# A change to a kernel

A Trainium2 kernel in Tile for eight cores. Each change is traced through the code before it is run; then its result is given, and at the end why.

## The inputs

From the reference program:

~~~python
kernel_name = 'mk_adj_ffn_d1_adj_r2_de0d4d'
~~~

The reference program's inputs, by name, type and shape, before any split over the cores:

~~~text
x: bfloat16 [4096, 128]
adj: bfloat16 [4096, 4096]
L0_gnn_neigh_W: bfloat16 [128, 128]
L0_gnn_lin_W: bfloat16 [128, 256]
L0_ffn_ln1_w: bfloat16 [128]
L0_ffn_ln2_w: bfloat16 [128]
L0_ffn_wq: bfloat16 [128, 128]
L0_ffn_wk: bfloat16 [64, 128]
L0_ffn_wv: bfloat16 [64, 128]
L0_ffn_wo: bfloat16 [128, 128]
L0_ffn_router_w: bfloat16 [8, 128]
L0_ffn_w1: bfloat16 [8, 341, 128]
L0_ffn_w2: bfloat16 [8, 128, 341]
L0_ffn_w3: bfloat16 [8, 341, 128]
~~~

## The kernel

This version passes the check below. Parts that the changes do not touch are left out, as marked.

~~~python
import numpy as np
from contextlib import ExitStack
import concourse.bass as bass
import concourse.tile as tile
from concourse import mybir
from concourse.masks import make_identity
BF = mybir.dt.bfloat16
F32 = mybir.dt.float32
FR = mybir.dt.float32r
I32 = mybir.dt.int32
ACTF = mybir.ActivationFunctionType
OP = mybir.AluOpType
AX = mybir.AxisListType
N = 4096
C = 128
NT = 512
HD = 32
NE = 8
HID = 341
GROUPS = [list(range(8))]
SUB = [(0, 114), (114, 114), (228, 113)]
def input_shard_spec():
    return {}
def _tables():
# ... lines 25 to 29 left out
    for r in range(8):
        cs[r, :, 0, :] = np.tile(cos[r::8].T, (4, 1))
        cs[r, :, 1, :] = np.tile(sin[r::8].T, (4, 1))
# ... lines 33 to 39 left out
def kernel(tc, ins, outs):
# ... lines 41 to 47 left out
    def rsqrt(pool, v, n, tag):
        it = pool.tile([128, n], I32, tag=tag + "i", name=tag + "i")
        y = pool.tile([128, n], F32, tag=tag + "y", name=tag + "y")
        h = pool.tile([128, n], F32, tag=tag + "h", name=tag + "h")
        t = pool.tile([128, n], F32, tag=tag + "t", name=tag + "t")
# ... lines 53 to 56 left out
        for _ in range(2):
# ... lines 58 to 62 left out
            eng.scalar_tensor_tensor(y[:], t[:], 1.5, y[:], op0=OP.add, op1=OP.mult)
        return y
    with ExitStack() as es:
        cp = es.enter_context(tc.sbuf_pool(name="const", bufs=1))
        wk_ = es.enter_context(tc.sbuf_pool(name="work", bufs=2))
        ident = cp.tile([128, 128], BF, name="ident")
        ident32 = cp.tile([128, 128], F32, name="ident32")
        maskf = cp.tile([128, 17], F32, name="maskf")
        ln1 = cp.tile([128, 1], BF, name="ln1")
        ln2 = cp.tile([128, 1], BF, name="ln2")
        ln1f = cp.tile([128, 1], F32, name="ln1f")
        ln2f = cp.tile([128, 1], F32, name="ln2f")
        W1T = cp.tile([128, NE * HID + 1], BF, name="W1T")
        W3T = cp.tile([128, NE * HID + 1], BF, name="W3T")
        W2T = cp.tile([114, 24, C], BF, name="W2T")
        WoA = cp.tile([64, 4, 130], F32, name="WoA")
        RwT = cp.tile([128, 8], F32, name="RwT")
        Qst = cp.tile([97, 4, NT + 48], FR, name="Qst")
        snd = [cp.tile([128, 384], FR, name=f"snd{i}") for i in range(2)]
        x1 = cp.tile([128, 4, C], F32, name="x1")
        xnr = cp.tile([128, 4, C], F32, name="xnr")
        KG = [cp.tile([128, 8, 384], FR, name="KG0"), None]
        gp = tc.sbuf_pool(name="gnnB", bufs=1)
        gpe = gp.__enter__()
        ga = tc.sbuf_pool(name="gnnA", bufs=1, side="right")
        gae = ga.__enter__()
        nw = gpe.tile([128, C], BF, name="nw")
        lw = gpe.tile([128, 2 * C], BF, name="lw")
        wq = gpe.tile([128, C], BF, name="wq")
        wkv = gpe.tile([128, C], BF, name="wkv")
        wo = gpe.tile([128, C], BF, name="wo")
        rw = gpe.tile([8, C], BF, name="rw")
        xo = gpe.tile([128, 4, C], BF, name="xo")
        WqT = gpe.tile([128, 2, C], FR, name="WqT")
        WkT = gpe.tile([128, 2, C], FR, name="WkT")
        WvT = gpe.tile([128, C], FR, name="WvT")
        L1T = gpe.tile([128, C], F32, name="L1T")
        L2T = gpe.tile([128, C], F32, name="L2T")
        nwc = gpe.tile([128, C], F32, name="nwc")
        MM = gpe.tile([128, 129], F32, name="MM")
        cs = gpe.tile([128, 2, NT], F32, name="cs")
        w1n = gpe.tile([128, 22, C], BF, name="w1n")
        w3n = gpe.tile([128, 22, C], BF, name="w3n")
        w2n = gpe.tile([128, NE, HID + 1], BF, name="w2n")
        xzf = gpe.tile([128, 4, C], F32, name="xzf")
        fo = gpe.tile([128, 4, C], F32, name="fo")
        foS = gpe.tile([128, 4, C], FR, name="foS")
        foT = gpe.tile([128, 4, C], F32, name="foT")
        fA = gae.tile([128, 32, C], FR, name="fA")
        adj_t = [gae.tile([128, N], BF, name=f"adj{b}") for b in range(4)]
# ... lines 113 to 117 left out
        def load_adj(b):
            for hf in range(2):
                nc.sync.dma_start(
                    out=adj_t[b][:, 2048 * hf:2048 * hf + 2048],
                    in_=adjv[bass.ds(pid, 1), b, :, 2048 * hf:2048 * hf + 2048].rearrange("o p j -> (o p) j"))
# ... lines 123 to 128 left out
        nc.scalar.dma_start(out=ln2[:], in_=ins["L0_ffn_ln2_w"].rearrange("(p o) -> p o", o=1))
        make_identity(nc, ident[:])
        nc.gpsimd.memset(foS[:, :, 127:128].bitcast(F32), 1.0)
        gate = gpe.tile([1, 4], F32, name="gate")
        nwl = gpe.tile([128, 1], F32, name="nwl")
        nc.gpsimd.tensor_copy(nwl[:], nw[:, 127:128])
        nc.gpsimd.tensor_scalar(nwc[:], nw[:], nwl[:, 0:1], 0.0, op0=OP.subtract, op1=OP.add)
        nc.gpsimd.tensor_copy(MM[:, 128:129], ident[:, 127:128])
        nc.gpsimd.memset(Qst[:, :, NT:].bitcast(F32), 0.0)
        chk = cp.tile([128, 20], F32, name="chk")
        ones1 = cp.tile([128, 1], F32, name="ones1")
        flag = cp.tile([1, 1], I32, name="flag")
        nc.gpsimd.memset(ones1[:], 1.0)
        nc.gpsimd.tensor_copy(ident32[:], ident[:])
        nc.gpsimd.memset(WoA[:], 0.0)
        nc.gpsimd.memset(WoA[32:33, :, 128:129], 1.0)
        nc.gpsimd.memset(w2n[:, :, HID:HID + 1], 0.0)
        nc.gpsimd.memset(W1T[:, NE * HID:], 0.0)
        nc.gpsimd.memset(W3T[:, NE * HID:], 0.0)
        st = gpe.tile([128, 4, 6], F32, name="st")
        for b in range(4):
            nc.vector.bn_stats(st[:, b, :], xo[:, b, :])
        me, mo, ve, vo = st[:, :, 1], st[:, :, 4], st[:, :, 2], st[:, :, 5]
        dm = gpe.tile([128, 4], F32, name="dm")
        mean = gpe.tile([128, 4], F32, name="mean")
        var = gpe.tile([128, 4], F32, name="var")
        nc.vector.tensor_tensor(dm[:], me, mo, op=OP.subtract)
        nc.vector.tensor_tensor(var[:], ve, vo, op=OP.add)
        nc.vector.tensor_tensor(mean[:], me, mo, op=OP.add)
# ... lines 158 to 182 left out
        for b in range(4):
            nc.vector.tensor_scalar(fo[:, b, :], xo[:, b, :], mean[:, b:b + 1], rs[:, b:b + 1],
                                    op0=OP.subtract, op1=OP.mult)
        nc.gpsimd.tensor_copy(ln1f[:], ln1[:])
        nc.gpsimd.tensor_copy(ln2f[:], ln2[:])
        pp = tc.psum_pool(name="psA", bufs=2)
        ppe = pp.__enter__()
        def bank():
            return ppe.tile([128, 512], F32, tag="mi", name="mi", bufs=3)
        def trbank():
            return ppe.tile([128, 1024], BF, tag="tr", name="tr", bufs=3)
        ats = {}
        nev = [0]
        def T(P, g, i):
            if i == 0:
                ats[P, g] = gae.tile([128, 8, 2, 128], FR, tag="at", name="at", bufs=5)
            at = ats[P, g]
            pt = trbank()
            av = adj_t[2 * P + i][:].rearrange("t (b p r) -> t r b p", b=4, r=8)
            for m in range(8):
                k = 8 * g + m
                nc.tensor.transpose(pt[:, 128 * m:128 * m + 128], av[:, k // 4, k % 4, :], ident[:])
            src = pt[:].rearrange("p (a b) -> p a b", a=8)
            if P == 0 and nev[0] % 2 == 1:
                nc.vector.tensor_copy(at[:, :, i, :], src)
            else:
                nc.scalar.copy(at[:, :, i, :], src)
            nev[0] += 1
        pAs = {}
        def M(P, g):
            if g == 0:
                pAs[P] = ppe.tile([128, 512], F32, tag="A", name="pA", bufs=2)
            at = ats.pop((P, g))
            for m in range(8):
                k = 8 * g + m
                nc.tensor.matmul(pAs[P][:, 0:256], lhsT=fA[:, k, :], rhs=at[:, m].rearrange("p i t -> p (i t)"),
                                 start=(k == 0), stop=(k == 31))
        def smalls1():
            p = trbank()
            nc.tensor.transpose(p[:, 0:128], lw[:, 0:128], ident[:])
            nc.tensor.transpose(p[:, 128:256], lw[:, 128:256], ident[:])
            nc.scalar.copy(L1T[:], p[:, 0:128])
            nc.scalar.copy(L2T[:], p[:, 128:256])
            pm = bank()
            nc.tensor.matmul(pm[:, 0:128], lhsT=nwc[:], rhs=L2T[:], start=True, stop=True)
            nc.scalar.copy(MM[:, 0:128], pm[:, 0:128])
        def smalls2():
# ... lines 230 to 243 left out
            for o in range(2):
                nc.scalar.copy(WvT[:, 64 * o:64 * o + 64], p[:, 192:256])
        def smalls3():
            p = trbank()
            nc.tensor.transpose(p[:, 0:128], wo[:], ident[:])
            nc.tensor.transpose(p[0:128, 128:136], rw[:], ident[0:8, 0:8])
            for h in range(4):
                nc.scalar.copy(WoA[0:32, h, 0:128], p[32 * h:32 * h + 32, 0:128])
            nc.scalar.copy(RwT[:], p[:, 128:136])
        def ownf1():
            p = bank()
            for b in range(4):
                nc.tensor.transpose(p[:, 128 * b:128 * b + 128], fo[:, b, :], ident32[:])
            nc.scalar.copy(foT[:].rearrange("p b c -> p (b c)"), p[:])
        def ownf2():
            pz = bank()
            for b in range(4):
                nc.tensor.matmul(pz[:, 128 * b:128 * b + 128], lhsT=foT[:, b, :], rhs=L1T[:], start=True, stop=True)
            nc.vector.tensor_tensor(xzf[:].rearrange("p b c -> p (b c)"), xo[:].rearrange("p b c -> p (b c)"), pz[:], op=OP.add)
        ATs = {}
        def evac_A(P):
            ATs[P] = wk_.tile([128, 2, 128], F32, tag="AT", name="AT")
            nc.vector.tensor_copy(ATs[P][:].rearrange("p i t -> p (i t)"), pAs.pop(P)[:, 0:256])
        def chain(P, qfirst):
            bs = (2 * P, 2 * P + 1)
            AT = ATs[P]
# ... lines 270 to 273 left out
            rd = wk_.tile([128, 2], F32, tag="rd", name="rd")
            nc.vector.tensor_scalar(rd[:], pzv[:, :, 128], 1.0, None, op0=OP.add)
            nc.vector.reciprocal(rd[:], rd[:])
            s6 = wk_.tile([128, 2, 6], F32, tag="s6", name="s6")
            mv = wk_.tile([128, 2, 2], F32, tag="mv", name="mv")
            va = wk_.tile([128, 2, 2], F32, tag="va", name="va")
# ... lines 280 to 288 left out
            hb = wk_.tile([128, 2, C], F32, tag="hb", name="hb")
# ... lines 290 to 297 left out
            hT = wk_.tile([128, 2, 256], FR, tag="hT", name="hT")
# ... lines 299 to 301 left out
            def proj(dst, w):
                for l in range(2):
                    nc.tensor.matmul(dst, lhsT=w, rhs=hT[:, l, :], start=(l == 0), stop=(l == 1))
            yield
            tb = slice(256 * P, 256 * P + 256)
            def kpart():
# ... lines 308 to 315 left out
                t1 = wk_.tile([128, 256], F32, tag="t1", name="t1", bufs=1)
                t2 = wk_.tile([128, 256], F32, tag="t2", name="t2", bufs=1)
# ... lines 318 to 323 left out
                for g in range(2):
                    ls = slice(64 * g + 32, 64 * g + 64)
                    nc.vector.tensor_tensor(sd[ls], t1[ls], sd[ls].bitcast(F32), op=OP.subtract)
            def qpart():
                pq = bank()
# ... lines 329 to 331 left out
                q1 = wk_.tile([128, 256], F32, tag="q1", name="q1", bufs=1)
                q2 = wk_.tile([128, 256], F32, tag="q2", name="q2", bufs=1)
                qh = wk_.tile([128, 256], FR, tag="qh", name="qh", bufs=1)
                nc.vector.tensor_tensor(q1[:], pqv[:, 0, :], cs[:, 0, tb], op=OP.mult)
                nc.vector.tensor_tensor(q2[:], pqv[:, 1, :], cs[:, 1, tb], op=OP.mult)
                nc.vector.tensor_tensor(q1[:], q1[:], q2[:], op=OP.add)
                nc.vector.tensor_copy(qh[:], q1[:])
                for h in range(4):
                    hs = slice(32 * h, 32 * h + 32)
                    nc.vector.tensor_tensor(Qst[64:96, h, tb], q1[hs, :], qh[hs, :].bitcast(F32), op=OP.subtract)
                    nc.scalar.copy(Qst[0:32, h, tb], qh[hs, :].bitcast(F32))
                    nc.gpsimd.tensor_copy(Qst[32:64, h, tb], qh[hs, :].bitcast(F32))
            for f in ((qpart, kpart) if qfirst else (kpart, qpart)):
                f()
                yield
        wprep = []
        for (t, TT) in ((w1n, W1T), (w3n, W3T)):
            for g in range(3):
                def f(t=t, TT=TT, g=g):
                    nk = min(8, 22 - 8 * g)
                    pw = trbank()
                    for m in range(nk):
                        nc.tensor.transpose(pw[:, 124 * m:124 * m + 124], t[0:124, 8 * g + m, :], ident[0:124, 0:124])
                    dst = TT[:, 0:NE * HID].rearrange("c (p k) -> c k p", k=22)[:, 8 * g:8 * g + nk, :]
                    nc.scalar.copy(dst, pw[:, 0:124 * nk].rearrange("c (k p) -> c k p", p=124))
                wprep.append(f)
        for g in range(3):
            def f(g=g):
                pw = trbank()
                for m in range(8):
                    u = 8 * g + m
                    e, j = divmod(u, 3)
                    o, n = SUB[j]
                    nc.tensor.transpose(pw[0:114, 128 * m:128 * m + 128], w2n[:, e, o:o + 114], ident[:])
                nc.scalar.copy(W2T[:, 8 * g:8 * g + 8, :].rearrange("p a b -> p (a b)"), pw[0:114, :])
            wprep.append(f)
        def gather(i):
            with tc.collective(replica_groups=GROUPS, shared_outs=[KG[i][:]], sems=1) as cc:
                (recv,) = cc.sems
                inc = cc.remote_dma_broadcast_einops(KG[i][:], snd[i][:], remote_sem=recv,
                                                     repeat="R p f -> S p R f")
                cc.wait_inc(recv, inc, acquire=[KG[i][:]])
        man = tc.manual_schedule(engines={mybir.EngineType.PE})
        man.__enter__()
# ... lines 376 to 389 left out
        T(1, 1, 0)
        ch = chain(0, False)
        next(ch)
        T(1, 2, 0)
        T(1, 3, 0)
# ... lines 395 to 397 left out
        T(1, 2, 1)
        M(1, 1)
        T(1, 3, 1)
        next(ch)
        M(1, 2)
        next(ch)
        M(1, 3)
        evac_A(1)
        gather(0)
        ga.__exit__(None, None, None)
        ap_ = es.enter_context(tc.sbuf_pool(name="att", bufs=1, side="right", reuse_waits="tile"))
        KG[1] = ap_.tile([128, 8, 384], FR, name="KG1")
        Vst = ap_.tile([128, 32, 2, 64], FR, name="Vst")
        KV = ap_.tile([97, 2, 32, 128], FR, name="KV")
        VR = ap_.tile([128, 32, 128], BF, name="VR")
        nc.gpsimd.memset(Vst[:, :, :, 32:64].bitcast(F32), 1.0)
        def relayout(i, c0, c1, e0, e1):
            for g in range(2):
                src = KG[i][:, :, 0:256].rearrange("p r (c i) -> p c r i", i=16)
                kd = KV[:, g, 16 * i:16 * i + 16, :].rearrange("p c (r i) -> p c r i", i=16)
                e0(kd[0:64, c0:c1], src[64 * g:64 * g + 64, c0:c1])
                e1(kd[64:96, c0:c1], src[64 * g:64 * g + 32, c0:c1])
        def vlayout(i, eng):
            vs = KG[i][:, :, 256:384].bitcast(BF).rearrange("p r (c i) -> p c r i", i=16)
            vd = VR[:, 16 * i:16 * i + 16, :].rearrange("p c (r i) -> p c r i", i=16)
            eng(vd, vs)
        def vsum(pv, c0):
            src = pv.rearrange("p c (l g d) -> p c l g d", l=2, g=2)
            tmp = wk_.tile([128, 8, 2, 32], F32, tag="vt", name="vt")
            nc.vector.tensor_copy(tmp[:], src[:, :, 0])
            nc.vector.tensor_tensor(Vst[:, c0:c0 + 8, :, 0:32], tmp[:], src[:, :, 1], op=OP.add)
        ch1 = chain(1, True)
        next(ch1)
        next(ch)
        smalls3()
        for f in wprep[0:5]:
            f()
        next(ch1)
        next(ch1)
        relayout(0, 0, 4, nc.scalar.copy, nc.scalar.copy)
        vlayout(0, nc.vector.tensor_copy)
        next(ch1)
        gather(1)
        for hf in range(2):
            pt = trbank()
            pv8 = pt[:].rearrange("p (c w) -> p c w", c=8)
            for c in range(8):
                nc.tensor.transpose(pv8[:, c, :], VR[:, 8 * hf + c, :], ident[:])
            vsum(pv8, 8 * hf)
        relayout(0, 4, 16, nc.vector.tensor_copy, nc.gpsimd.tensor_copy)
        for f in wprep[5:]:
            f()
        man.__exit__(None, None, None)
        pp.__exit__(None, None, None)
        gp.__exit__(None, None, None)
        al = es.enter_context(tc.sbuf_pool(name="attL", bufs=1, reuse_waits="tile"))
        every = [al.tile([128, 8, 256], BF, name=f"every{i}") for i in range(2)]
        scale = float(1.0 / np.sqrt(np.float32(HD)))
        acc = [al.tile([128, 2, C], F32, name=f"acc{i}") for i in range(2)]
        acp = [al.tile([128, 2, C], F32, name=f"acp{i}") for i in range(2)]
        flatT = [al.tile([128, 256], BF, name=f"flatT{i}") for i in range(2)]
        wgt = [al.tile([128, 2, 8], F32, name=f"wgt{i}") for i in range(2)]
        olT = [al.tile([64, 4, 256], F32, name=f"olT{i}") for i in range(2)]
        x2s = [al.tile([128, 2, C], F32, name=f"x2{i}") for i in range(2)]
        def post_z(hf, b, alloc):
            x2 = x2s[hf]
            rl = chk[:, 8 * hf:8 * hf + 8].rearrange("p (b h) -> p b h", b=2)
            if True:
                for g in range(2):
                    z = alloc[0]()
                    zv = z[:].rearrange("p (i w) -> p i w", i=2)
                    for i in range(2):
                        h = 2 * g + i
                        nc.tensor.matmul(zv[:, i, 0:129], lhsT=olT[hf][:, h, 128 * b:128 * b + 128], rhs=WoA[:, h, 0:129],
                                         start=True, stop=True)
                    nc.vector.reciprocal(rl[:, b, 2 * g:2 * g + 2], zv[:, :, 128])
                    for i in range(2):
                        h = 2 * g + i
                        nc.vector.scalar_tensor_tensor(x2[:, b, :], zv[:, i, 0:128], rl[:, b, h:h + 1],
                                                       xnr[:, 2 * hf + b, :] if h == 0 else x2[:, b, :], op0=OP.mult, op1=OP.add)
            yield
        def post(hf, alloc, tanh):
            bs = slice(2 * hf, 2 * hf + 2)
            x2 = x2s[hf]
            nc.gpsimd.tensor_tensor(acc[hf][:], x1[:, bs, :], x2[:], op=OP.add)
            sq = wk_.tile([128, 2, C], F32, tag="sq", name="sq", bufs=1)
            ssq = chk[:, 16 + 2 * hf:18 + 2 * hf]
            for b in range(2):
                nc.vector.scalar_tensor_tensor(sq[:, b, :], x2[:, b, :], 1.0, x2[:, b, :], op0=OP.mult, op1=OP.mult,
                                               accum_out=ssq[:, b:b + 1])
            nc.vector.tensor_scalar(ssq, ssq, 1.0 / 128, 1e-6, op0=OP.mult, op1=OP.add)
            rr = rsqrt(wk_, ssq, 2, "rc")
            fl = wk_.tile([128, 2, C], F32, tag="fl", name="fl", bufs=1)
            for b in range(2):
                nc.vector.tensor_scalar(fl[:, b, :], x2[:, b, :], rr[:, b:b + 1], None, op0=OP.mult)
            for _ in range(4):
                yield
            pf = alloc[0]()
            for b in range(2):
                nc.tensor.transpose(pf[:, 128 * b:128 * b + 128], fl[:, b, :], ident32[:])
            fT = wk_.tile([128, 256], F32, tag="fT", name="fT", bufs=1)
            nc.vector.tensor_scalar(fT[:], pf[:, 0:256], ln2f[:, 0:1], None, op0=OP.mult)
            nc.vector.tensor_copy(flatT[hf][:], fT[:])
            yield
            pl = alloc[0]()
            plv = pl[:, 0:16].rearrange("p (b e) -> p b e", b=2)
            for b in range(2):
                nc.tensor.matmul(plv[:, b, :], lhsT=fT[:, 128 * b:128 * b + 128], rhs=RwT[:], start=True, stop=True)
            mx = wk_.tile([128, 2], F32, tag="mx", name="mx")
            lg = wk_.tile([128, 2, 8], F32, tag="lg", name="lg")
            t8 = wk_.tile([128, 2, 8], F32, tag="t8", name="t8")
            bc = lambda t: t.unsqueeze(2).to_broadcast([128, 2, 8])
            nc.vector.tensor_reduce(mx[:], plv, axis=AX.X, op=OP.max)
            nc.vector.tensor_tensor(lg[:], plv, bc(mx[:]), op=OP.subtract)
            yield
            yield
            if tanh:
                nc.scalar.activation(lg[:], lg[:], ACTF.Tanh, scale=0.5)
                nu = wk_.tile([128, 2, 8], F32, tag="nu", name="nu")
                nc.vector.tensor_scalar(nu[:], lg[:], 1.0, None, op0=OP.add)
                nc.vector.tensor_scalar(lg[:], lg[:], -1.0, 1.0, op0=OP.mult, op1=OP.add)
                nc.vector.reciprocal(lg[:], lg[:])
                nc.vector.tensor_tensor(lg[:], lg[:], nu[:], op=OP.mult)
            else:
                nc.scalar.activation(lg[:], lg[:], ACTF.Exp)
            zs = wk_.tile([128, 2], F32, tag="zs", name="zs")
            nc.vector.tensor_reduce(zs[:], lg[:], axis=AX.X, op=OP.add)
            nc.vector.reciprocal(zs[:], zs[:])
            nc.vector.tensor_tensor(lg[:], lg[:], bc(zs[:]), op=OP.mult)
            for b in range(2):
                nc.vector.max(t8[:, b, :], lg[:, b, :])
            den = wk_.tile([128, 2], F32, tag="den", name="den")
            msk = wk_.tile([128, 2, 8], F32, tag="msk", name="msk")
            nc.vector.scalar_tensor_tensor(den[:], t8[:, :, 0], 1e-9, t8[:, :, 1], op0=OP.add, op1=OP.add)
            nc.vector.tensor_tensor(msk[:], lg[:], t8[:, :, 1:2].to_broadcast([128, 2, 8]), op=OP.is_ge)
            nc.vector.reciprocal(den[:], den[:])
            nc.vector.tensor_tensor(lg[:], lg[:], msk[:], op=OP.mult)
            nc.vector.tensor_tensor(wgt[hf][:], lg[:], bc(den[:]), op=OP.mult)
            yield
        posts = []
        alloc = [None]
        def step_posts():
            if posts:
                if next(posts[0], 1) == 1:
                    posts.pop(0)
        with tc.psum_pool(name="psS", bufs=2, reuse_waits="tile") as pp:
            O = [[pp.tile([128, 512], F32, tag=f"O{g}{q}", name=f"O{g}{q}", bufs=1) for q in range(2)] for g in range(2)]
            Ov = [[O[g][q][0:64, :].rearrange("p (h t) -> p h t", h=2) for q in range(2)] for g in range(2)]
            xn_ = [0]
            def xalloc():
                xn_[0] ^= 1
                return pp.tile([128, 512], F32, tag=f"O{xn_[0]}0", name="xb", bufs=1)
            alloc[0] = xalloc
            def vprep(i):
                S = pp.tile([128, 2, 512], F32, tag="S", name="pvt")
                Sb = S[:].rearrange("p a w -> p (a w)").bitcast(BF).rearrange("p (c w) -> p c w", w=128)
                for c in range(16):
                    nc.tensor.transpose(Sb[:, c, :], VR[:, 16 * i + c, :], ident[:])
                for hf in range(2):
                    vsum(Sb[:, 8 * hf:8 * hf + 8, :], 16 * i + 8 * hf)
            items = [(c, 1, g) for c in range(16) for g in range(2)]
            items += [(c, 2, g) for c in range(16, 24, 2) for g in range(2)]
            items += [(c, 4, g) for c in range(24, 32, 4) for g in range(2)]
            def emit_S(it):
                c0, m, g = it
                S = pp.tile([128, 2, 512], F32, tag="S", name="S")
                n = NT - 16 * c0
                Sv = S[:].rearrange("p a w -> p (a w)").rearrange("p (d h w) -> p d h w", d=m, h=2)
                for d in range(m):
                    q0 = 16 * (c0 + d)
                    if m == 1:
                        for i in range(2):
                            nc.tensor.matmul(Sv[:, 0, i, 0:n], lhsT=KV[0:96, g, c0, :], rhs=Qst[0:96, 2 * g + i, q0:q0 + n],
                                             start=True, stop=True)
                    else:
                        nc.tensor.matmul(Sv[:, d, :, 0:n], lhsT=KV[0:96, g, c0 + d, :], rhs=Qst[0:96, 2 * g:2 * g + 2, q0:q0 + n],
                                         start=True, stop=True)
                return Sv
            def emit_exp(it, Sv):
                c0, m, g = it
                n = NT - 16 * c0
                P = al.tile([128, 1024], FR, tag="P", name="P", bufs=4)
                Pv = P[:].rearrange("p (d h w) -> p d h w", d=m, h=2)
                nc.scalar.activation(Pv[:, :, :, 0:n].rearrange("p d h w -> p (d h) w"),
                                     Sv[:, :, :, 0:n].rearrange("p d h w -> p (d h) w"), ACTF.Exp, scale=scale)
                mask_P(Pv, m)
                return Pv
            def mask_P(Pv, m):
                Pd = Pv[:, :, :, 0:16].rearrange("p d h w -> p (d h) w")
                nc.vector.scalar_tensor_tensor(Pd, Pd.bitcast(F32), 1e30, maskf[:, 0:16].unsqueeze(1).to_broadcast([128, 2 * m, 16]),
                                               op0=OP.min, op1=OP.mult)
            def emit_PV(it, Pv):
                c0, m, g = it
                n = NT - 16 * c0
                for d in range(m):
                    c = c0 + d
                    V = Vst[:, c, g, :]
                    if c < 16:
                        n0 = 256 - 16 * c
                        nc.tensor.matmul(Ov[g][1][:, :, 0:256], lhsT=V, rhs=Pv[:, 0, :, n0:n],
                                         start=(c == 0), stop=False, skip_group_check=True)
                        nc.tensor.matmul(Ov[g][0][:, :, 16 * c:256], lhsT=V, rhs=Pv[:, 0, :, 0:n0],
                                         start=(c == 0), stop=(c == 15), skip_group_check=True)
                    else:
                        nc.tensor.matmul(Ov[g][1][:, :, 16 * c - 256:256], lhsT=V, rhs=Pv[:, d, :, 0:n - 16 * d],
                                         start=False, stop=(c == 31), skip_group_check=True)
            def evac_ol(q, j0, j1):
                for g in range(2):
                    nc.vector.tensor_copy(olT[q][:, 2 * g:2 * g + 2, j0:j1], Ov[g][q][:, :, j0:j1])
            S_ = {0: emit_S(items[0])}
            S_[1] = emit_S(items[1])
            for i, it in enumerate(items):
                Pv = emit_exp(it, S_.pop(i))
                if i == 10:
                    relayout(1, 0, 16, nc.vector.tensor_copy, nc.gpsimd.tensor_copy)
                    vlayout(1, nc.vector.tensor_copy)
                if i == 16:
                    vprep(1)
                if i + 2 < len(items):
                    S_[i + 2] = emit_S(items[i + 2])
                if i > 0:
                    emit_PV(items[i - 1], prevP)
                prevP = Pv
                done = items[i - 1][0] + items[i - 1][1] - 1 if i > 0 and items[i - 1][2] == 1 else 0
                if done == 15:
                    evac_ol(0, 0, 256)
                    posts += [post_z(0, 0, alloc), post_z(0, 1, alloc), post(0, alloc, False)]
                elif done == 23:
                    evac_ol(1, 0, 128)
                    posts.append(post_z(1, 0, alloc))
                else:
                    step_posts()
            emit_PV(items[-1], prevP)
            evac_ol(1, 128, 256)
            posts += [post_z(1, 1, alloc), post(1, alloc, True)]
            npre = len(posts) - 2
        res = cp.tile([128, 4, C], BF, name="res")
        ov = out.rearrange("(b p r) c -> p b r c", b=4, p=128, r=8)
        with tc.psum_pool(name="psM", bufs=6, reuse_waits="tile") as pp:
            def ab():
                return pp.tile([128, 512], F32, tag="ab", name="ab")
            alloc[0] = ab
            ybs = {}
            def W2(hf, u, hh, k):
                e, j = divmod(u, 3)
                n = SUB[j][1]
                if j == 0:
                    ybs[e] = pp.tile([128, 512], F32, tag="y", name="yb", bufs=2)
                yb = ybs[e]
                for b in range(2):
                    nc.tensor.matmul(yb[:, 128 * b:128 * b + 128], lhsT=hh[0:n, k, 128 * b:128 * b + 128],
                                     rhs=W2T[0:n, u, :], start=(j == 0 and b == 0), stop=(j == 2),
                                     skip_group_check=True)
                if j == 2:
                    if e % 2 == 0:
# ... lines 653 to 655 left out
                    else:
                        ysc = acp[hf] if e == 1 else al.tile([128, 2, C], F32, tag="ysc", name="ysc", bufs=2)
# ... lines 658 to 663 left out
            def moe(hf):
                pend = []
                for pr_ in range(12):
# ... lines 667 to 674 left out
                    sa = al.tile([114, 512], BF, tag="sa", name="sa", bufs=3)
                    nc.scalar.activation(sa[:], pa[0:114, :], ACTF.Silu)
                    hh = al.tile([114, 2, 256], BF, tag="hh", name="hh", bufs=4)
# ... lines 678 to 689 left out
            def check_flag():
                g1 = wk_.tile([128, 20], F32, tag="g1", name="g1")
                ct = wk_.tile([128, 1], F32, tag="ct", name="ct")
                nc.vector.tensor_scalar(g1[:], chk[:], 1e-33, None, op0=OP.is_ge)
                nc.vector.scalar_tensor_tensor(g1[:], chk[:], 1e30, g1[:], op0=OP.is_le, op1=OP.mult, accum_out=ct[:])
                pc = ab()
                nc.tensor.matmul(pc[0:1, 0:1], lhsT=ct[:], rhs=ones1[:], start=True, stop=True)
                nc.vector.tensor_copy(flag[:], pc[0:1, 0:1])
                yield
            def true_max_rows():
                dti = al.tile([128, 1024], I32, tag="P", name="dti", bufs=4)
                nc.gpsimd.iota(dti[:], pattern=[[128, 8], [1, 8], [8, 16]], base=0, channel_multiplier=-8)
                neg = al.tile([128, 1024], F32, tag="P", name="neg", bufs=4)
                nc.vector.tensor_copy(neg[:], dti[:])
                nc.vector.tensor_scalar(neg[:], neg[:], maskf[:, 16:17], -1e30, op0=OP.is_gt, op1=OP.mult)
                nc.gpsimd.memset(KV[96:97].bitcast(F32), 1.0)
                for h in range(4):
                    for b in range(4):
                        mxg = wk_.tile([128, 8], F32, tag="mxg", name="mxg")
                        ng = 2 * b + 2
                        for q in range(ng):
                            S = ab()
                            nc.tensor.matmul(S[:], lhsT=Qst[0:96, h, 128 * b:128 * b + 128],
                                             rhs=KV[0:96, h // 2, 4 * q:4 * q + 4, :].rearrange("p c k -> p (c k)"),
                                             start=True, stop=True)
                            if q >= 2 * b:
                                o = 512 * (q - 2 * b)
                                Sm = al.tile([128, 1024], F32, tag="P", name="Sm", bufs=4)
                                nc.vector.tensor_tensor(Sm[:, 0:512], S[:], neg[:, o:o + 512], op=OP.add)
                                nc.vector.tensor_reduce(mxg[:, q:q + 1], Sm[:, 0:512], axis=AX.X, op=OP.max)
                            else:
                                nc.vector.tensor_reduce(mxg[:, q:q + 1], S[:], axis=AX.X, op=OP.max)
                        mxr = wk_.tile([128, 1], F32, tag="mxr", name="mxr")
                        nc.vector.tensor_reduce(mxr[:], mxg[:, 0:ng], axis=AX.X, op=OP.max)
                        pr = ab()
                        nc.tensor.matmul(pr[0:1, 0:128], lhsT=mxr[:], rhs=ident32[:], start=True, stop=True)
                        nc.vector.tensor_scalar(Qst[96:97, h, 128 * b:128 * b + 128], pr[0:1, 0:128], -1.0, None, op0=OP.mult)
            def safe_attention():
                Oa = [[ab() for q in range(2)] for g in range(2)]
                for g in range(2):
                    for q in range(2):
                        Ov[g][q] = Oa[g][q][0:64, :].rearrange("p (h t) -> p h t", h=2)
                for c in range(32):
                    for g in range(2):
                        n = NT - 16 * c
                        P = al.tile([128, 1024], FR, tag="P", name="P2", bufs=4)
                        Pv = P[:].rearrange("p (d h w) -> p d h w", d=1, h=2)
                        for i in range(2):
                            S = pp.tile([128, 512], F32, tag="y", name="S2", bufs=2)
                            nw_ = max(n, 64)
                            nc.tensor.matmul(S[:, 0:nw_], lhsT=KV[:, g, c, :], rhs=Qst[:, 2 * g + i, 16 * c:16 * c + nw_],
                                             start=True, stop=True)
                            nc.scalar.activation(Pv[:, 0, i, 0:n], S[:, 0:n], ACTF.Exp, scale=scale)
                        mask_P(Pv, 1)
                        emit_PV((c, 1, g), Pv)
                for q in range(2):
                    evac_ol(q, 0, 256)
            posts.append(check_flag())
            for hf in range(2):
                moe(hf)
                if hf == 0:
                    bad = nc.values_load(flag[0:1, 0:1], min_val=0, max_val=2560)
                    with tc.If(bad < 2560, preferred_fallthrough_block=False):
                        true_max_rows()
                        safe_attention()
                        posts += [post_z(q, b, alloc) for q in range(2) for b in range(2)]
                        posts += [post(0, alloc, False), post(1, alloc, False)]
                        while posts:
                            step_posts()
                        moe(0)
# ... lines 760 to 768 left out
~~~

## The check

Each version is built for the chip and then run in the instruction-level simulator with its race detector on. The run must end, and the outputs must be finite and agree with the reference within bounds. A version can fail by a data race, a semaphore race, a deadlock, NaN or inf, wrong values, a read of memory that it has not written, or a refusal by the build. The simulator fills memory that was never written with NaN and refuses most reads of bytes that still belong to an earlier tile. Tile gives a tile its slot at its first write; tiles of one tag take their slots in the order in which the code first writes them, while other ready work may be reordered; a deadlock over slots is found when the kernel is built.

## Change 1, to the kernel above

~~~diff
--- before.py
+++ after.py
@@ -77,13 +77,12 @@
         W2T = cp.tile([114, 24, C], BF, name="W2T")
         WoA = cp.tile([64, 4, 130], F32, name="WoA")
         RwT = cp.tile([128, 8], F32, name="RwT")
-        Qst = cp.tile([97, 4, NT + 48], FR, name="Qst")
+        Qst = cp.tile([97, 4, 2, 304], FR, name="Qst")
         snd = [cp.tile([128, 384], FR, name=f"snd{i}") for i in range(2)]
         x1 = cp.tile([128, 4, C], F32, name="x1")
         xnr = cp.tile([128, 4, C], F32, name="xnr")
-        KG = [cp.tile([128, 8, 384], FR, name="KG0"), None]
-        gp = tc.sbuf_pool(name="gnnB", bufs=1)
-        gpe = gp.__enter__()
+        KG = [cp.tile([128, 8, 384], FR, name="KG")] * 2
+        gpe = es.enter_context(tc.sbuf_pool(name="gnnB", bufs=1))
         ga = tc.sbuf_pool(name="gnnA", bufs=1, side="right")
         gae = ga.__enter__()
         nw = gpe.tile([128, C], BF, name="nw")
@@ -134,7 +133,7 @@
         nc.gpsimd.tensor_copy(nwl[:], nw[:, 127:128])
         nc.gpsimd.tensor_scalar(nwc[:], nw[:], nwl[:, 0:1], 0.0, op0=OP.subtract, op1=OP.add)
         nc.gpsimd.tensor_copy(MM[:, 128:129], ident[:, 127:128])
-        nc.gpsimd.memset(Qst[:, :, NT:].bitcast(F32), 0.0)
+        nc.gpsimd.memset(Qst[:, :, :, 256:].bitcast(F32), 0.0)
         chk = cp.tile([128, 20], F32, name="chk")
         ones1 = cp.tile([128, 1], F32, name="ones1")
         flag = cp.tile([1, 1], I32, name="flag")
@@ -187,10 +186,12 @@
         nc.gpsimd.tensor_copy(ln2f[:], ln2[:])
         pp = tc.psum_pool(name="psA", bufs=2)
         ppe = pp.__enter__()
+        bankf = [lambda: ppe.tile([128, 512], F32, tag="mi", name="mi", bufs=3),
+                 lambda: ppe.tile([128, 1024], BF, tag="tr", name="tr", bufs=3)]
         def bank():
-            return ppe.tile([128, 512], F32, tag="mi", name="mi", bufs=3)
+            return bankf[0]()
         def trbank():
-            return ppe.tile([128, 1024], BF, tag="tr", name="tr", bufs=3)
+            return bankf[1]()
         ats = {}
         nev = [0]
         def T(P, g, i):
@@ -338,9 +339,9 @@
                 nc.vector.tensor_copy(qh[:], q1[:])
                 for h in range(4):
                     hs = slice(32 * h, 32 * h + 32)
-                    nc.vector.tensor_tensor(Qst[64:96, h, tb], q1[hs, :], qh[hs, :].bitcast(F32), op=OP.subtract)
-                    nc.scalar.copy(Qst[0:32, h, tb], qh[hs, :].bitcast(F32))
-                    nc.gpsimd.tensor_copy(Qst[32:64, h, tb], qh[hs, :].bitcast(F32))
+                    nc.vector.tensor_tensor(Qst[64:96, h, P, 0:256], q1[hs, :], qh[hs, :].bitcast(F32), op=OP.subtract)
+                    nc.scalar.copy(Qst[0:32, h, P, 0:256], qh[hs, :].bitcast(F32))
+                    nc.gpsimd.tensor_copy(Qst[32:64, h, P, 0:256], qh[hs, :].bitcast(F32))
             for f in ((qpart, kpart) if qfirst else (kpart, qpart)):
                 f()
                 yield
@@ -395,21 +396,23 @@
         T(1, 0, 1)
         T(1, 1, 1)
         M(1, 0)
+        next(ch)
         T(1, 2, 1)
         M(1, 1)
         T(1, 3, 1)
         next(ch)
+        gather(0)
         M(1, 2)
-        next(ch)
         M(1, 3)
         evac_A(1)
-        gather(0)
+        smalls3()
+        man.__exit__(None, None, None)
+        pp.__exit__(None, None, None)
         ga.__exit__(None, None, None)
         ap_ = es.enter_context(tc.sbuf_pool(name="att", bufs=1, side="right", reuse_waits="tile"))
-        KG[1] = ap_.tile([128, 8, 384], FR, name="KG1")
         Vst = ap_.tile([128, 32, 2, 64], FR, name="Vst")
         KV = ap_.tile([97, 2, 32, 128], FR, name="KV")
-        VR = ap_.tile([128, 32, 128], BF, name="VR")
+        VR = ap_.tile([128, 16, 128], BF, name="VR")
         nc.gpsimd.memset(Vst[:, :, :, 32:64].bitcast(F32), 1.0)
         def relayout(i, c0, c1, e0, e1):
             for g in range(2):
@@ -419,37 +422,13 @@
                 e1(kd[64:96, c0:c1], src[64 * g:64 * g + 32, c0:c1])
         def vlayout(i, eng):
             vs = KG[i][:, :, 256:384].bitcast(BF).rearrange("p r (c i) -> p c r i", i=16)
-            vd = VR[:, 16 * i:16 * i + 16, :].rearrange("p c (r i) -> p c r i", i=16)
+            vd = VR[:].rearrange("p c (r i) -> p c r i", i=16)
             eng(vd, vs)
         def vsum(pv, c0):
             src = pv.rearrange("p c (l g d) -> p c l g d", l=2, g=2)
             tmp = wk_.tile([128, 8, 2, 32], F32, tag="vt", name="vt")
             nc.vector.tensor_copy(tmp[:], src[:, :, 0])
             nc.vector.tensor_tensor(Vst[:, c0:c0 + 8, :, 0:32], tmp[:], src[:, :, 1], op=OP.add)
-        ch1 = chain(1, True)
-        next(ch1)
-        next(ch)
-        smalls3()
-        for f in wprep[0:5]:
-            f()
-        next(ch1)
-        next(ch1)
-        relayout(0, 0, 4, nc.scalar.copy, nc.scalar.copy)
-        vlayout(0, nc.vector.tensor_copy)
-        next(ch1)
-        gather(1)
-        for hf in range(2):
-            pt = trbank()
-            pv8 = pt[:].rearrange("p (c w) -> p c w", c=8)
-            for c in range(8):
-                nc.tensor.transpose(pv8[:, c, :], VR[:, 8 * hf + c, :], ident[:])
-            vsum(pv8, 8 * hf)
-        relayout(0, 4, 16, nc.vector.tensor_copy, nc.gpsimd.tensor_copy)
-        for f in wprep[5:]:
-            f()
-        man.__exit__(None, None, None)
-        pp.__exit__(None, None, None)
-        gp.__exit__(None, None, None)
         al = es.enter_context(tc.sbuf_pool(name="attL", bufs=1, reuse_waits="tile"))
         every = [al.tile([128, 8, 256], BF, name=f"every{i}") for i in range(2)]
         scale = float(1.0 / np.sqrt(np.float32(HD)))
@@ -541,96 +520,119 @@
                 if next(posts[0], 1) == 1:
                     posts.pop(0)
         with tc.psum_pool(name="psS", bufs=2, reuse_waits="tile") as pp:
-            O = [[pp.tile([128, 512], F32, tag=f"O{g}{q}", name=f"O{g}{q}", bufs=1) for q in range(2)] for g in range(2)]
-            Ov = [[O[g][q][0:64, :].rearrange("p (h t) -> p h t", h=2) for q in range(2)] for g in range(2)]
-            xn_ = [0]
-            def xalloc():
-                xn_[0] ^= 1
-                return pp.tile([128, 512], F32, tag=f"O{xn_[0]}0", name="xb", bufs=1)
-            alloc[0] = xalloc
+            O = [[None, None], [None, None]]
+            Ov = [[None, None], [None, None]]
+            def open_O(q):
+                for g in range(2):
+                    O[g][q] = pp.tile([128, 512], F32, tag=f"O{g}{q}", name=f"O{g}{q}", bufs=1)
+                    Ov[g][q] = O[g][q][0:64, :].rearrange("p (h t) -> p h t", h=2)
+            def mbank(tags):
+                n_ = [0]
+                def f(dt=F32):
+                    n_[0] ^= 1
+                    return pp.tile([128, 512 if dt == F32 else 1024], dt, tag=tags[n_[0]], name="xb", bufs=1)
+                return f
+            early, late = mbank(("O01", "O11")), mbank(("O00", "O10"))
+            alloc[0] = late
+            bankf[:] = [early, lambda: early(BF)]
             def vprep(i):
-                S = pp.tile([128, 2, 512], F32, tag="S", name="pvt")
-                Sb = S[:].rearrange("p a w -> p (a w)").bitcast(BF).rearrange("p (c w) -> p c w", w=128)
-                for c in range(16):
-                    nc.tensor.transpose(Sb[:, c, :], VR[:, 16 * i + c, :], ident[:])
                 for hf in range(2):
-                    vsum(Sb[:, 8 * hf:8 * hf + 8, :], 16 * i + 8 * hf)
-            items = [(c, 1, g) for c in range(16) for g in range(2)]
-            items += [(c, 2, g) for c in range(16, 24, 2) for g in range(2)]
-            items += [(c, 4, g) for c in range(24, 32, 4) for g in range(2)]
+                    pt = bankf[1]()
+                    pv8 = pt[:].rearrange("p (c w) -> p c w", c=8)
+                    for c in range(8):
+                        nc.tensor.transpose(pv8[:, c, :], VR[:, 8 * hf + c, :], ident[:])
+                    vsum(pv8, 16 * i + 8 * hf)
+            def diag(hf):
+                b = 16 * hf
+                cm = [(b + c, 2) for c in range(0, 8, 2)] + [(b + c, 4) for c in range(8, 16, 4)]
+                return [(hf, c, m, g) for (c, m) in cm for g in range(2)]
+            items = diag(0)
+            nA = len(items)
+            items += [(1, c, 2, g) for c in range(0, 16, 2) for g in range(2)]
+            items += diag(1)
+            def span(hf, c):
+                lo = max(0, c - 16 * hf) * 16
+                return lo, 256 - lo
             def emit_S(it):
-                c0, m, g = it
+                hf, c0, m, g = it
                 S = pp.tile([128, 2, 512], F32, tag="S", name="S")
-                n = NT - 16 * c0
                 Sv = S[:].rearrange("p a w -> p (a w)").rearrange("p (d h w) -> p d h w", d=m, h=2)
                 for d in range(m):
-                    q0 = 16 * (c0 + d)
-                    if m == 1:
-                        for i in range(2):
-                            nc.tensor.matmul(Sv[:, 0, i, 0:n], lhsT=KV[0:96, g, c0, :], rhs=Qst[0:96, 2 * g + i, q0:q0 + n],
-                                             start=True, stop=True)
-                    else:
-                        nc.tensor.matmul(Sv[:, d, :, 0:n], lhsT=KV[0:96, g, c0 + d, :], rhs=Qst[0:96, 2 * g:2 * g + 2, q0:q0 + n],
-                                         start=True, stop=True)
+                    lo, _ = span(hf, c0 + d)
+                    n = span(hf, c0)[1]
+                    nc.tensor.matmul(Sv[:, d, :, 0:n], lhsT=KV[0:96, g, c0 + d, :], rhs=Qst[0:96, 2 * g:2 * g + 2, hf, lo:lo + n],
+                                     start=True, stop=True)
                 return Sv
             def emit_exp(it, Sv):
-                c0, m, g = it
-                n = NT - 16 * c0
+                hf, c0, m, g = it
+                n = span(hf, c0)[1]
                 P = al.tile([128, 1024], FR, tag="P", name="P", bufs=4)
                 Pv = P[:].rearrange("p (d h w) -> p d h w", d=m, h=2)
                 nc.scalar.activation(Pv[:, :, :, 0:n].rearrange("p d h w -> p (d h) w"),
                                      Sv[:, :, :, 0:n].rearrange("p d h w -> p (d h) w"), ACTF.Exp, scale=scale)
-                mask_P(Pv, m)
+                if c0 >= 16 * hf:
+                    mask_P(Pv, m)
                 return Pv
             def mask_P(Pv, m):
                 Pd = Pv[:, :, :, 0:16].rearrange("p d h w -> p (d h) w")
                 nc.vector.scalar_tensor_tensor(Pd, Pd.bitcast(F32), 1e30, maskf[:, 0:16].unsqueeze(1).to_broadcast([128, 2 * m, 16]),
                                                op0=OP.min, op1=OP.mult)
             def emit_PV(it, Pv):
-                c0, m, g = it
-                n = NT - 16 * c0
+                hf, c0, m, g = it
                 for d in range(m):
                     c = c0 + d
-                    V = Vst[:, c, g, :]
-                    if c < 16:
-                        n0 = 256 - 16 * c
-                        nc.tensor.matmul(Ov[g][1][:, :, 0:256], lhsT=V, rhs=Pv[:, 0, :, n0:n],
-                                         start=(c == 0), stop=False, skip_group_check=True)
-                        nc.tensor.matmul(Ov[g][0][:, :, 16 * c:256], lhsT=V, rhs=Pv[:, 0, :, 0:n0],
-                                         start=(c == 0), stop=(c == 15), skip_group_check=True)
-                    else:
-                        nc.tensor.matmul(Ov[g][1][:, :, 16 * c - 256:256], lhsT=V, rhs=Pv[:, d, :, 0:n - 16 * d],
-                                         start=False, stop=(c == 31), skip_group_check=True)
+                    lo, n = span(hf, c)
+                    nc.tensor.matmul(Ov[g][hf][:, :, lo:256], lhsT=Vst[:, c, g, :], rhs=Pv[:, d, :, 0:n],
+                                     start=(c == 0), stop=(c == 16 * hf + 15), skip_group_check=True)
             def evac_ol(q, j0, j1):
                 for g in range(2):
                     nc.vector.tensor_copy(olT[q][:, 2 * g:2 * g + 2, j0:j1], Ov[g][q][:, :, j0:j1])
-            S_ = {0: emit_S(items[0])}
-            S_[1] = emit_S(items[1])
+            next(ch)
+            ch1 = chain(1, True)
+            next(ch1)
+            relayout(0, 0, 4, nc.scalar.copy, nc.gpsimd.tensor_copy)
+            vlayout(0, nc.vector.tensor_copy)
+            vprep(0)
+            relayout(0, 4, 16, nc.vector.tensor_copy, nc.gpsimd.tensor_copy)
+            open_O(0)
+            S_ = {0: emit_S(items[0]), 1: emit_S(items[1])}
+            prevP = None
             for i, it in enumerate(items):
+                if i == nA:
+                    for _ in ch1:
+                        pass
+                    open_O(1)
+                    bankf[:] = [late, lambda: late(BF)]
                 Pv = emit_exp(it, S_.pop(i))
-                if i == 10:
+                if i in (1, 3, 5):
+                    next(ch1)
+                if i == 5:
+                    gather(1)
+                if i == nA + 4:
                     relayout(1, 0, 16, nc.vector.tensor_copy, nc.gpsimd.tensor_copy)
                     vlayout(1, nc.vector.tensor_copy)
-                if i == 16:
+                if i == nA + 8:
                     vprep(1)
                 if i + 2 < len(items):
                     S_[i + 2] = emit_S(items[i + 2])
                 if i > 0:
                     emit_PV(items[i - 1], prevP)
                 prevP = Pv
-                done = items[i - 1][0] + items[i - 1][1] - 1 if i > 0 and items[i - 1][2] == 1 else 0
-                if done == 15:
+                if i == nA:
                     evac_ol(0, 0, 256)
                     posts += [post_z(0, 0, alloc), post_z(0, 1, alloc), post(0, alloc, False)]
-                elif done == 23:
+                elif i > 0 and items[i - 1] == (1, 22, 2, 1):
                     evac_ol(1, 0, 128)
                     posts.append(post_z(1, 0, alloc))
+                elif i > nA + 8 and i % 2 == 0 and wprep:
+                    wprep.pop(0)()
                 else:
                     step_posts()
             emit_PV(items[-1], prevP)
             evac_ol(1, 128, 256)
+            while wprep:
+                wprep.pop(0)()
             posts += [post_z(1, 1, alloc), post(1, alloc, True)]
-            npre = len(posts) - 2
         res = cp.tile([128, 4, C], BF, name="res")
         ov = out.rearrange("(b p r) c -> p b r c", b=4, p=128, r=8)
         with tc.psum_pool(name="psM", bufs=6, reuse_waits="tile") as pp:
@@ -709,7 +711,7 @@
                         ng = 2 * b + 2
                         for q in range(ng):
                             S = ab()
-                            nc.tensor.matmul(S[:], lhsT=Qst[0:96, h, 128 * b:128 * b + 128],
+                            nc.tensor.matmul(S[:], lhsT=Qst[0:96, h, b // 2, 128 * (b % 2):128 * (b % 2) + 128],
                                              rhs=KV[0:96, h // 2, 4 * q:4 * q + 4, :].rearrange("p c k -> p (c k)"),
                                              start=True, stop=True)
                             if q >= 2 * b:
@@ -723,25 +725,26 @@
                         nc.vector.tensor_reduce(mxr[:], mxg[:, 0:ng], axis=AX.X, op=OP.max)
                         pr = ab()
                         nc.tensor.matmul(pr[0:1, 0:128], lhsT=mxr[:], rhs=ident32[:], start=True, stop=True)
-                        nc.vector.tensor_scalar(Qst[96:97, h, 128 * b:128 * b + 128], pr[0:1, 0:128], -1.0, None, op0=OP.mult)
+                        nc.vector.tensor_scalar(Qst[96:97, h, b // 2, 128 * (b % 2):128 * (b % 2) + 128], pr[0:1, 0:128], -1.0, None, op0=OP.mult)
             def safe_attention():
                 Oa = [[ab() for q in range(2)] for g in range(2)]
                 for g in range(2):
                     for q in range(2):
                         Ov[g][q] = Oa[g][q][0:64, :].rearrange("p (h t) -> p h t", h=2)
-                for c in range(32):
-                    for g in range(2):
-                        n = NT - 16 * c
-                        P = al.tile([128, 1024], FR, tag="P", name="P2", bufs=4)
-                        Pv = P[:].rearrange("p (d h w) -> p d h w", d=1, h=2)
-                        for i in range(2):
+                for hf in range(2):
+                    for c in range(16 * hf + 16):
+                        lo, n = span(hf, c)
+                        for g in range(2):
+                            P = al.tile([128, 1024], FR, tag="P", name="P2", bufs=4)
+                            Pv = P[:].rearrange("p (d h w) -> p d h w", d=2, h=2)[:, 0:1]
                             S = pp.tile([128, 512], F32, tag="y", name="S2", bufs=2)
-                            nw_ = max(n, 64)
-                            nc.tensor.matmul(S[:, 0:nw_], lhsT=KV[:, g, c, :], rhs=Qst[:, 2 * g + i, 16 * c:16 * c + nw_],
+                            Sv = S[:].rearrange("p (h w) -> p h w", h=2)
+                            nc.tensor.matmul(Sv[:, :, 0:n], lhsT=KV[:, g, c, :], rhs=Qst[:, 2 * g:2 * g + 2, hf, lo:256],
                                              start=True, stop=True)
-                            nc.scalar.activation(Pv[:, 0, i, 0:n], S[:, 0:n], ACTF.Exp, scale=scale)
-                        mask_P(Pv, 1)
-                        emit_PV((c, 1, g), Pv)
+                            nc.scalar.activation(Pv[:, 0, :, 0:n], Sv[:, :, 0:n], ACTF.Exp, scale=scale)
+                            if c >= 16 * hf:
+                                mask_P(Pv, 1)
+                            emit_PV((hf, c, 1, g), Pv)
                 for q in range(2):
                     evac_ol(q, 0, 256)
             posts.append(check_flag())
~~~

### Trace

1. Hunks in order.
 - Const pool: `Qst` becomes `[97, 4, 2, 304]`; one `KG` serves both halves; `gnnB` stays open to the end.
 - `memset` covers `Qst[:, :, :, 256:]`.
 - `bank`/`trbank` go through `bankf`.
 - `qpart` writes `Qst[..., P, 0:256]`.
 - `next(ch)` and `gather(0)` move earlier; `smalls3` and the `psA` exit move ahead of attention; `VR` halves.
 - `ch1`, `relayout(0)` and `wprep` move into `psS`, on tags O01/O11 (early) and O00/O10 (late).
 - Items are rebuilt per query half, with `span`; `npre` goes.
 - The fallback branch gets the new `Qst` indices.

2. Space: is there room with `gnnB` open beside `attL` and `att`? Bytes per partition, each tile rounded up to 32.
 - Const: 256+512+96+128 (four ln) + 5472+5472+6144+2080+32+9728+3072+2048+2048+12288+96+32+32+1024 = 50560.
 - Work: AT 2048, rd/s6/mv/va 320, hb 2048, hT 4096, t1/t2 2048, q1/q2/qh 3072, vt 4096, sq/fl/fT 3072, `rc` 256, softmax smalls 704, flag/max smalls 384: 22144.
 - gnnB: weights and xo 2816, WqT/WkT 2048, WvT/L1T/L2T/nwc 2048, MM 544, cs 4096, w1n/w3n 11264, w2n 5472, xzf/fo/foS/foT 8192, smalls 256, perhaps 128 for a `rsqrt`: 36864.
 - att: 16384+32768+4096 = 53248.
 - attL: every 8192, acc/acp 4096, flatT 1024, wgt 128, olT 8192, x2s 2048, P 16384, ysc 2048, sa 3072, hh 4096 = 49280.
 - Total 212096. The Trainium skill's SBUF page gives 224 KiB less 16 KiB, about 208 KiB, or about 212,800. About 700 bytes remain; a left-out `rsqrt` in `chain` takes 256. The printed tiles fit, narrowly. Earlier, gnnA's 90112 beside 109568 on the left makes 199680.

3. PSUM banks. `psA` closes before `psS` opens. `psS` holds four O tags of one bank and S at 2 x 2 banks: eight. A BF `[128, 1024]` tile is 2048 bytes, the same as `[128, 512]` F32, so the tag mix fits one bank.

4. Do the generators reach `kpart` before each gather? The passing code calls `next(ch)` three times before `gather(0)`; the new code calls it after `T(1, 1, 0)`, after `M(1, 0)` and after `T(1, 3, 1)`: three. The fourth (`qpart`) runs in `psS`. For `ch1` the old count before `gather(1)` is four; now one up front plus i = 1, 3, 5 is four, and `gather(1)` follows the third of these in trip 5. Counts agree, so `snd[0]` and `snd[1]` are written first.

5. Does `ch` carry a psA bank across the pool's exit? At its last yield `kpart` is done, and `qpart` begins with `pq = bank()`, reading `hT` from SBUF; `bankf` is by then `early`. `evac_A(1)` has copied pA into `ATs[1]`. Nothing printed crosses.

6. Can two early banks starve the chain where three plus three served? The bodies of `chain` and `kpart` are partly left out; the printed `qpart` uses one bank, read into q1 and q2. `vprep(0)` takes two in turn, each drained by its own `vsum`. A slot cycle would need a bank still to be read when the next but one, on the same tag, is first written, and no printed line shows that.

7. Shared `KG`: can a peer's second broadcast land on data still being read? `relayout(0, ...)` and `vlayout(0, ...)` come before the loop, so ahead of `gather(1)` in the code. `shared_outs=[KG[i][:]]` declares the buffer to Tile, so the local reads precede the collective's write of it and the ready signal that peers wait for. `acquire=[KG[i][:]]` orders the later `relayout(1)` after arrival. `VR` is likewise one tile: `vprep(0)`'s transposes read it before `vlayout(1)` rewrites it, a tracked order.

8. Items by hand. `diag(0)`: c = 0, 2, 4, 6 with m = 2, then 8, 12 with m = 4, twice for g: nA = 12. Then 16 full items (12 to 27) and `diag(1)` at 28 to 39.
 - First, c0 = 0, m = 2: n = 256, Sv row width 256, each d fills one bank; d = 1 reads 16..272.
 - Item c0 = 8, m = 4: row width 128, n = 128.
 - Last, c0 = 28, hf = 1: n = 64, d = 3 reads 240..304, the exact end of 304. Columns 256..304 are zeroed by the memset on all 97 partitions, so nothing unwritten is read.

9. PV accumulation. `start=(c == 0)` has lo = 0 and covers all 2 x 256 columns of the bank in both halves; later c add at `lo:256`. Nothing else starts in that bank until evacuation. Query half 1 sees c = 0..15 unmasked and 16..31 masked; half 0 only 0..15. That matches the causal cover of the old indices.

10. Timing of data. Item 28's S is emitted at i = 26, after `relayout(1)` at i = 16; its PV at i = 29, after `vprep(1)` at i = 20. `evac_ol(0)` at i = 12 follows PV of item 11. The match `(1, 22, 2, 1)` is item 35, so i = 36; columns 0:128 are complete because c = 24 starts at lo = 128. The Trainium skill's PSUM page allows a synchronised read in mid-group.

11. O tags. `early` is used until `ch1` is exhausted at i = 12, then `open_O(1)`; its first write is at i = 13. `late` first allocates in `post_z` at i = 13, after `evac_ol(0)` reads O00/O10. In code order every predecessor's readers come first.

12. Posts. Steps run at i = 13..21 (9), odd 23..35 (7), then 37 and 39. `post_z` takes two each, `post(0)` ten: done at step 14, i = 31. `post_z(1, 0)` enters at i = 36 and ends at 39. `wprep` pops at 22, 24, ..., 34 and 38: eight of nine, the `while` takes the last. So flatT[0], wgt[0] and the W tables precede `moe(0)`. No printed line reads `npre`; `moe` is partly left out, so a use there cannot be excluded.

13. Fallback branch. `b // 2`, `128 * (b % 2)` index the two halves; row 96 is written for all four b. In `safe_attention` Sv is `[128, 2, 256]` in one bank, n = 256 - lo, P uses d = 0 of width 256. The floor of 64 columns is dropped, and the last trip streams 2 x 16 = 32; the passing PV at c = 31 already streams 32 FR columns. `span` gives the same lo to `emit_PV`.

14. Operand legality. `relayout(0, 0, 4, nc.scalar.copy, nc.gpsimd.tensor_copy)` reads KG and writes KV, both SBUF, so GpSimd never meets PSUM. `smalls3` reads wo and rw, still open, with ScalarE evacuating.

15. Weighing: no fault follows from the printed lines. The riskiest access is the second broadcast into the single `KG`, closed by `shared_outs`; behind it stand the tight space total and the two-bank chain. The forecast is a pass, with a build refusal for space or a slot deadlock as the remaining risks.

Verdict before the run: it passes the check (chance of passing: 66 in 100).

### Result

The version passed the check.

## Why change 1 passed

A near version read memory that it had not written, or went out of bounds:

~~~text
concourse.bass_interp.WorkerFailure: Worker process crashed during simulation: 1 (exit code 1), 2 (exit code 1), 3 (exit code 1), 4 (exit code 1), 5 (exit code 1), 6 (exit code 1), 8 (exit code 1)
Worker 1 raised RuntimeError: Attempt to read data for sbuf tensor Qst_114 (id: 18) accessed memory that's partially uninitialized
(The other workers' errors are in this exception's `raised`, and on stderr.)
~~~

From that version to this one (the hunks that bear on the fault; 4 others are left out):

~~~diff
--- before.py
+++ after.py
@@ -78,5 +78,5 @@
         WoA = cp.tile([64, 4, 130], F32, name="WoA")
         RwT = cp.tile([128, 8], F32, name="RwT")
-        Qst = cp.tile([97, 4, NT + 48], FR, name="Qst")
+        Qst = cp.tile([97, 4, 2, 304], FR, name="Qst")
         snd = [cp.tile([128, 384], FR, name=f"snd{i}") for i in range(2)]
         x1 = cp.tile([128, 4, C], F32, name="x1")
@@ -134,5 +134,5 @@
         nc.gpsimd.tensor_scalar(nwc[:], nw[:], nwl[:, 0:1], 0.0, op0=OP.subtract, op1=OP.add)
         nc.gpsimd.tensor_copy(MM[:, 128:129], ident[:, 127:128])
-        nc.gpsimd.memset(Qst[:, :, NT:].bitcast(F32), 0.0)
+        nc.gpsimd.memset(Qst[:, :, :, 256:].bitcast(F32), 0.0)
         chk = cp.tile([128, 20], F32, name="chk")
         ones1 = cp.tile([128, 1], F32, name="ones1")
@@ -340,7 +340,7 @@
                 for h in range(4):
                     hs = slice(32 * h, 32 * h + 32)
-                    nc.vector.tensor_tensor(Qst[64:96, h, tb], q1[hs, :], qh[hs, :].bitcast(F32), op=OP.subtract)
-                    nc.scalar.copy(Qst[0:32, h, tb], qh[hs, :].bitcast(F32))
-                    nc.gpsimd.tensor_copy(Qst[32:64, h, tb], qh[hs, :].bitcast(F32))
+                    nc.vector.tensor_tensor(Qst[64:96, h, P, 0:256], q1[hs, :], qh[hs, :].bitcast(F32), op=OP.subtract)
+                    nc.scalar.copy(Qst[0:32, h, P, 0:256], qh[hs, :].bitcast(F32))
+                    nc.gpsimd.tensor_copy(Qst[32:64, h, P, 0:256], qh[hs, :].bitcast(F32))
             for f in ((qpart, kpart) if qfirst else (kpart, qpart)):
                 f()
@@ -561,6 +561,5 @@
                     lo, _ = span(hf, c0 + d)
                     n = span(hf, c0)[1]
-                    q0 = 256 * hf + lo
-                    nc.tensor.matmul(Sv[:, d, :, 0:n], lhsT=KV[0:96, g, c0 + d, :], rhs=Qst[0:96, 2 * g:2 * g + 2, q0:q0 + n],
+                    nc.tensor.matmul(Sv[:, d, :, 0:n], lhsT=KV[0:96, g, c0 + d, :], rhs=Qst[0:96, 2 * g:2 * g + 2, hf, lo:lo + n],
                                      start=True, stop=True)
                 return Sv
~~~

The easiest place to break was the scores' over-read. In `emit_S`, `n = span(hf, c0)[1]` serves every `d`, while `lo` advances by 16 per chunk. Item 0 (half 0, `c0` = 0, `m` = 2) therefore reads columns 0..256 for `d` = 0 and 16..272 for `d` = 1.

The near version kept one flat axis with `q0 = 256 * hf + lo`, zeroed only `Qst[:, :, NT:]`, and wrote half 1's columns 256..512 in `ch1`'s `qpart`. That `qpart` likely runs at the `next(ch1)` of trip 3, since one yield of `chain` seems to lie in left-out lines. `emit_S(items[0])` comes before the loop, so columns 256..272 were still unwritten. The message names tensor `Qst_114` as "partially uninitialized"; it does not name the instruction, so item 0's matmul is the likely reader.

Here `Qst` is `[97, 4, 2, 304]`, and `nc.gpsimd.memset(Qst[:, :, :, 256:].bitcast(F32), 0.0)` gives each half its own pad of 48 zeros. The furthest read ends at 240 + 64 = 304 (`c0` = 28, `d` = 3); half 0's `c0` = 12 has the same `lo` = 240 and `n` = 64 at `d` = 3. The rule, that bytes must be written before they are read, comes from the check and the message.

The passing kernel ran both chains before `emit_S`, and its overrun past `NT` hit the zeroed tail.

On a chip. No chip run of this version is shown, and a pass in the simulator leaves that open.

The trace in hindsight. The forecast was right. Step 8 decided it: it ran `d` = 1 to "16..272" and the last trip to "240..304", and closed both on the memset of columns 256..304; the first is the read that the near version left uncovered.

Step 12 is false: "`post(0)` ten: done at step 14, i = 31". `post` has 4 + 1 + 2 + 1 = 8 yields, so nine calls finish it; with four for the two `post_z`, that is step 13, at i = 29. The conclusion stands.

Steps 2, 4, 5 and 6 rested partly on left-out lines; the pass settles that the space and the two-bank chain suffice in this build.

To carry over. When a tile's columns come to be filled in two stages and a batched read uses the first chunk's width for later chunks, compute the last column each early read touches and check who has written it by then.
